# A change to a kernel

A Trainium2 kernel in raw Bass. Each change is traced through the code before it is run; then its result is given, and at the end why.

## The inputs

From the reference program:

~~~python
kernel_name = 'mk_rec_standalone_d1_rec_r8_0aeb01'
~~~

The reference program's inputs, by name, type and shape:

~~~text
r_group: int32 [512, 48]
L0_rec_person_embed: float32 [12501, 256]
L0_rec_first_embed: float32 [12500, 1]
L0_rec_p: float32 [256]
L0_rec_W1: float32 [256, 30]
L0_rec_b1: float32 [30]
L0_rec_W2: float32 [30, 1]
L0_rec_b2: float32 [1]
~~~

## The kernel

This version passes the check below. Lines that stand in the diff are not repeated here, as marked.

~~~python
import concourse.bass as bass
from concourse import mybir
from contextlib import ExitStack
def group_scores_program(nc, r_group, table, p, w1, b1, w2, b2, sum_rows, gate_rows, out):
    F32, I32 = mybir.dt.float32, mybir.dt.int32
    ALU, ACT, AX = mybir.AluOpType, mybir.ActivationFunctionType, mybir.AxisListType
    P = 128
    B, G = r_group.shape
    PERSONS, WIDTH = table.shape
    D = WIDTH - 2
    FIRSTS = PERSONS - 1
# ... lines 12 to 23 stand in the diff
    U = CH * QB
    SEGS = 3
    SEG = PAIRS // SEGS
    OB = 2 * QB
    GT = OB * G // P
    STEP_QUADS = 4
    STEP_B = STEP_QUADS * QB
    STEPS = B // STEP_B
    HALF_TILE = P // 2
    TILE_ROWS = B * G // P
    SOON = 2 * GT
# ... lines 35 to 48 stand in the diff
            return ctx.enter_context(nc.sbuf_tensor(name, shape, dt))
        def psum(name, shape):
            return ctx.enter_context(nc.psum_tensor(name, shape, F32))
        def sem(name):
            return ctx.enter_context(nc.semaphore(name))
        ident = sb("ident", [P, P])
# ... lines 55 to 61 stand in the diff
        raw_soon = sb("raw_soon", [P, SOON], I32)
        soon = sb("soon", [P, SOON])
        soon_neg = sb("soon_neg", [P, SOON])
        soon_idx = sb("soon_idx", [P, SOON], I32)
        raw_rows = sb("raw_rows", [IH, 2, P], I32)
        rows_in = sb("rows_in", [IH, 2, P])
        rows_neg = sb("rows_neg", [IH, 2, P])
        rows_of_persons = sb("rows_of_persons", [IH, 2, P])
        person_idx = sb("person_idx", [P, TILE_ROWS], I32)
        from_end = sb("from_end", [P, TILE_ROWS], I32)
        firsts_table = sb("firsts_table", [P, TILE_ROWS, 2])
        firsts = sb("firsts", [P, TILE_ROWS])
        group_of = sb("group_of", [P, GT, P])
        oct_of = sb("oct_of", [P, OCTS_BLOCK])
# ... lines 76 to 94 stand in the diff
        s_soon_idx, s_rows_ready, s_rowsT, s_idx = sem("s_soon_idx"), sem("s_rows_ready"), sem("s_rowsT"), sem("s_idx")
        s_gath_even = [sem("s_gath_even0"), sem("s_gath_even1")]
        s_gath_odd = [sem("s_gath_odd0"), sem("s_gath_odd1")]
        s_tabled = sem("s_tabled")
        s_firsts, s_by_oct = sem("s_firsts"), sem("s_by_oct")
        s_masks = sem("s_masks")
        s_members = sem("s_members")
        s_ringed = sem("s_ringed")
        s_first_seg = sem("s_first_seg")
        s_edve = sem("s_edve")
        s_eact = sem("s_eact")
# ... lines 106 to 125 stand in the diff
        def rows_of(slot, k0, nk):
            return pairs[:, slot, :, :, (k0 - 1) * RN:(k0 - 1 + nk) * RN].rearrange("p c b (k i) -> p (c b) k i", i=RN)
        def steps(eng, body):
            body(0)
            with eng.Fori(1, STEPS - 1) as n:
                body(n)
            body(STEPS - 1)
        def is_first(n):
            return isinstance(n, int) and n == 0
        def is_last(n):
            return isinstance(n, int) and n == STEPS - 1
        def quads_to(n, q):
            return STEP_QUADS * n + q + 1
        def rows_dve(n, q):
# ... lines 140 to 147 stand in the diff
            @block.sync
            def _(sp):
                flat = r_group.rearrange("b i -> (b i)")
                sp.dma_start(raw_soon[:, :], flat[0:SOON * P].rearrange("(j r) -> r j", r=P),
                             allow_slow_non_contiguous=True).then_inc(s_soon, 16)
                sp.dma_start(raw_rows[:, :, :], flat.rearrange("(h n r) -> n h r", h=2, r=P)).then_inc(s_rows, 16)
                sp.wait_ge(s_zero, 1)
                sp.dma_start(weights[:, :, 1:1 + HID], w1.rearrange("(c p) h -> p c h", p=P)).then_inc(s_const, 16)
                sp.dma_start(weights[:, :, 0:1], p.rearrange("(c p a) -> p c a", p=P, a=1),
# ... lines 157 to 198 stand in the diff
                sp.wait_ge(s_out, 16)
            @block.gpsimd
            def _(pool):
                def gather(o, tiles, done):
                    for j in tiles:
                        tile = GT * o + j
                        idx = (soon_idx if tile < SOON else person_idx)[:, tile:tile + 1]
                        nc.gpsimd.indirect_dma_start(
                            gathered[:, o % 2, j, :], None, table[:, :],
                            bass.IndirectOffsetOnAxis(ap=idx, axis=0)).then_inc(done[o % 2], 16)
                def gather_even(o):
                    gather(o, range(GT - 1), s_gath_even)
                def gather_odd(o):
                    gather(o, (GT - 1,), s_gath_odd)
                def multiply(n, q):
                    quad = STEP_QUADS * n + q
                    pool.wait_ge(s_ringed, quad + 1)
                    if quad >= 2:
# ... lines 217 to 227 stand in the diff
                                        base=0, pattern=[[-1, P]], channel_multiplier=1).then_inc(s_ident, 1)
                pool.wait_ge(s_soon_idx, 1)
# ... lines 230 to 241 stand in the diff
                nc.gpsimd.affine_select(out=oct_of[:, :], in_=oct_of[:, :], compare_op=ALU.is_ge, fill=0.0, base=0,
                                        pattern=[[-OB, OCTS_BLOCK]], channel_multiplier=1).then_inc(s_ident0, 1)
                pool.wait_ge(s_ident0, 3)
                nc.gpsimd.affine_select(out=groups8, in_=groups8, compare_op=ALU.is_ge, fill=0.0, base=G - 1,
# ... lines 246 to 259 stand in the diff
                def link(ins):
                    chain[0] += 1
                    ins.then_inc(s_chain, 1)
                    dve.wait_ge(s_chain, chain[0])
                def person_rows(idx, rows, neg, raw):
                    nc.vector.tensor_scalar(neg, raw, 0.0, None, ALU.is_lt)
                    link(nc.vector.tensor_scalar(rows, raw, float(PERSONS - 1), float(-PERSONS), ALU.min, ALU.max))
# ... lines 267 to 273 stand in the diff
                dve.wait_ge(s_rows, 16)
                link(nc.vector.tensor_copy(rows_in[:, :, :], raw_rows[:, :, :]))
                person_rows(rows_of_persons[:, :, :], rows_of_persons[:, :, :], rows_neg[:, :, :],
# ... lines 277 to 284 stand in the diff
                dve.wait_ge(s_const, 16 * (2 * QB + 4))
                link(nc.vector.tensor_reduce(out=w2_sum[:, :], in_=w2_all[:, :], axis=AX.X, op=ALU.add))
                link(nc.vector.tensor_scalar(w2_sum[:, :], w2_sum[:, :], 0.25, None, ALU.mult))
                nc.vector.scalar_tensor_tensor(out=bias2[:, :], in0=bias2[:, :], scalar=0.5, in1=w2_sum[:, :],
# ... lines 289 to 295 stand in the diff
                        dve.wait_ge(s_ringed, quads_to(n, q))
                        if not (is_first(n) and q < 2):
                            dve.wait_ge(s_score, quads_to(n, q - 2))
# ... lines 299 to 305 stand in the diff
                link(nc.vector.tensor_copy(firsts[:, :], firsts_table[:, :, 0]))
                nc.vector.copy_predicated(firsts[:, :], from_end[:, :], firsts_table[:, :, 1]).then_inc(s_firsts, 1)
                def pooled(g, num, sums, weight):
                    dve.wait_ge(s_exp, g + 1)
                    link(nc.vector.tensor_tensor_reduce(out=sums, in0=sums, in1=weight, scale=1.0, scalar=0.0,
                                                        op0=ALU.mult, op1=ALU.add, accum_out=num))
                for g in range(FG - 1):
                    pooled(g, stat[:, NUM, g:g + 1], all_sums[:, g, :], all_gates[:, g, :])
# ... lines 314 to 333 stand in the diff
                def transpose_quad(q, octs):
                    slot = q // 2
                    if q % 2 == 0:
                        pe.wait_ge(s_gath_even[slot], 16 * (GT - 1) * octs)
                        parts = ((0, 0, P, 0), (1, 0, HALF_TILE, P))
                    else:
                        pe.wait_ge(s_gath_odd[slot], 16 * octs)
                        parts = ((2, 0, P, HALF_TILE), (1, HALF_TILE, P, 0))
                    for c in range(CH):
                        for j, p0, p1, col in parts:
                            last = nc.tensor.transpose(members[:, q % 2, c * QB * G + col:c * QB * G + col + p1 - p0],
                                                       gathered[p0:p1, slot, j, c * P:(c + 1) * P], ident[p0:p1, p0:p1])
                    last.then_inc(s_members, 1)
                pe.wait_ge(s_rows_ready, 1)
                for k, rows in enumerate((rows_of_persons, rows_neg)):
                    for h in range(2):
                        last = nc.tensor.transpose(members[:, 1, (2 * k + h) * IH:(2 * k + h + 1) * IH], rows[:, h, :],
                                                   ident[0:IH, 0:IH])
                last.then_inc(s_rowsT, 1)
                transpose_quad(0, 1)
# ... lines 354 to 413 stand in the diff
                def ring_quad(n, q):
                    act.wait_ge(s_members, quads_to(n, q))
                    if q % 2:
                        slot, o = q // 2, 2 * n + q // 2
                        nc.scalar.copy(firsts_table[:, bass.ds(GT * o, GT), :], gathered[:, slot, :, D:D + 2]).then_inc(s_tabled, 1)
                    if not is_first(n):
                        act.wait_ge(s_edve, quads_to(n - 1, q))
# ... lines 421 to 431 stand in the diff
                                last = nc.scalar.activation(pairs[:, q % 2, c, t, col:col + G - 1 - a],
                                                            ringed[:, q, u, a + 1:G], ACT.Copy,
                                                            scale=ringed[:, q, u, a:a + 1])
                        col += G - 1 - a
                    last.then_inc(s_eact, 1)
                for q in range(2):
                    ring_quad(0, q)
# ... lines 439 to 450 stand in the diff
                    for q in range(STEP_QUADS):
# ... lines 452 to 459 stand in the diff
                            act.wait_ge(s_sumout[q], 16 * n)
# ... lines 461 to 490 stand in the diff
    import concourse.bacc as _bacc
    from concourse import mybir as _mybir
    from concourse.bass_utils import run_bass_kernel_spmd as _run
    nc = _bacc.Bacc("TRN2", target_bir_lowering=False, num_devices=1)
    person, first = _np.asarray(inputs['L0_rec_person_embed']), _np.asarray(inputs['L0_rec_first_embed'])
    laid_out = {'r_group': inputs['r_group'],
                'table': _np.concatenate([person, _np.concatenate([first, first[-1:]]),
                                          _np.concatenate([first[:1], first])], axis=1)}
    for name in _INS[3:]:
        laid_out[name] = inputs[name]
    arrays, args = {}, []
    for name, value in laid_out.items():
        a = _np.ascontiguousarray(value)
        arrays[f"in_{name}_dram"] = a
        args.append(nc.dram_tensor(f"in_{name}_dram", a.shape, _mybir.dt.from_np(a.dtype), kind="ExternalInput").ap())
    groups, members = inputs['r_group'].shape
    scratch = (groups, members * (members - 1) // 2)
    for name in ("sum_rows", "gate_rows"):
        args.append(nc.dram_tensor(name, scratch, _mybir.dt.float32, kind="Internal").ap())
    args.append(nc.dram_tensor("out_0_dram", (groups,), _mybir.dt.float32, kind="ExternalOutput").ap())
    group_scores_program(nc, *args)
    r = _run(nc, [arrays], core_ids=[0])
    return r.results[0]["out_0_dram"]
~~~

## The check

Each version is built for the chip and then run in the instruction-level simulator with its race detector on. The run must end, and the outputs must be finite and agree with the reference within bounds. A version can fail by a data race, a semaphore race, a deadlock, NaN or inf, wrong values, a read of memory that it has not written, or a refusal by the build. The simulator fills memory that was never written with NaN and refuses most reads of bytes that still belong to an earlier tile. The race detector takes semaphore waits and drains, with what follows from them, as order. Queue order serves between TensorE's matmuls and transposes, except in the row-tile case below; on another engine it does not order a compute instruction's write after an earlier compute instruction's read, whatever the distance. It also counts as data races, when nothing orders them, two engines on one PSUM bank and 32-partition quadrant, reads included; two matmuls from different row tiles of one tiling mode into one bank and quadrant; and two Pool instructions in which different Q7 cores both read or both write the same 16 partitions, the cores being counted from each operand's start partition. A wait on an engine's compute instruction covers its earlier compute instructions. Most reads of SBUF or PSUM bytes last written under another tensor's name are refused, padding included.

## Change 1, to the kernel above

~~~diff
--- before.py
+++ after.py
@@ -12,12 +12,15 @@
     HID = w1.shape[1]
     CH = D // P
     PAIRS = G * (G - 1) // 2
+    XH = 0
     HEADS = 2
-    RN = G - HEADS
-    ROWS = RN // 2 - 1
-    HALF = RN // 2
+    LEAD = XH + HEADS
+    RN = G - LEAD
+    ROWS = (RN - 1) // 2
+    HALF = RN // 2 if RN % 2 == 0 else 0
     HALF_AT = ROWS * RN
     HEADS_AT = HALF_AT + HALF
+    X_AT = HEADS_AT + sum(G - 1 - XH - a for a in range(HEADS))
     RING = G + ROWS
     QB = 4
     CT = P // QB
@@ -35,14 +38,21 @@
     SMALL = 2.0 ** -60
     ROWS_FIRST = -(-SEG // RN)
     ROWS_DVE = (16, 17, 16, 17)
-    ROWS_DVE_LAST = (16, 16, 16, 16)
+    ROWS_DVE_LAST = (15, 15, 15, 15)
     GATE_STRIDE = CT // QB
+    PQ = 2
+    GATE_ROWS = max(SEGS, STEP_QUADS)
+    QUARTER = SEG // QB
+    TAIL = SEGS * CT
+    EARLY_STEP = STEPS - 5
     FG = B // P
     LATE = P - STEP_B
+    LAST_ORDER = (0, 2, 1)
     OCTS_BLOCK = P // OB
     IH = TILE_ROWS // 2
     assert D == CH * P and PAIRS == SEGS * SEG and SEG <= 512 and GT * P == OB * G and 2 * QB * G == 3 * P and 1 + HID <= CT
-    assert STEPS * STEP_B == B and TILE_ROWS == STEPS * 2 * GT and HEADS_AT + 2 * G - 3 == PAIRS
+    assert STEPS * STEP_B == B and TILE_ROWS == STEPS * 2 * GT and X_AT + sum(G - 1 - a for a in range(XH)) == PAIRS
+    assert GATE_ROWS <= GATE_STRIDE and STEP_QUADS == 2 * PQ and 2 * SEG <= X_AT and SEG + QUARTER <= 512
     assert ROWS_FIRST < min(ROWS_DVE + ROWS_DVE_LAST) and max(ROWS_DVE + ROWS_DVE_LAST) < ROWS
     with ExitStack() as ctx:
         def sb(name, shape, dt=F32):
@@ -55,7 +65,8 @@
         spread = sb("spread", [P, P])
         weights = sb("weights", [P, CH, CT])
         bias1 = sb("bias1", [P, 1])
-        gate_w = sb("gate_w", [P, CT])
+        w2_col = sb("w2_col", [P, 1])
+        gate_w = sb("gate_w", [P, GATE_ROWS, CT])
         bias2 = sb("bias2", [P, 1])
         w2_all = sb("w2_all", [P, HID])
         w2_sum = sb("w2_sum", [P, 1])
@@ -76,19 +87,23 @@
         firsts_octs = sb("firsts_octs", [P, FG, OCTS_BLOCK])
         gathered = sb("gathered", [P, 2, GT, D + 2])
         ringed = sb("ringed", [P, STEP_QUADS, U, RING])
-        pairs = sb("pairs", [P, 2, CH, QB, PAIRS])
+        pairs = sb("pairs", [P, 2, CH, QB, X_AT])
         hidden = sb("hidden", [P, STEP_QUADS, PAIRS])
-        gates = sb("gates", [P, PAIRS])
+        gates = sb("gates", [P, 2, PQ, QUARTER])
         all_sums = sb("all_sums", [P, FG, PAIRS])
         all_gates = sb("all_gates", [P, FG, PAIRS])
-        last_sums = sb("last_sums", [P, PAIRS])
+        last_gates = sb("last_gates", [TAIL, SEG])
+        last_sums = sb("last_sums", [TAIL, SEG])
         stat = sb("stat", [P, 5, FG])
-        DEN, RDEN, NUM, FIRST, TOTAL = range(5)
-        last_stat = sb("last_stat", [P, 3])
-        total_last = sb("total_last", [P, FG])
+        DEN, NUM, RDEN, FIRST, TOTAL = range(5)
+        last_stat = sb("last_stat", [TAIL, 2])
+        last_rden = sb("last_rden", [P, 1])
         result = sb("result", [FG, P])
         members = psum("members", [P, 2, 512])
         score = psum("score", [P, 2, SEGS, 512])
+        gates_of = [score[:, h, 0:PQ, SEG:SEG + QUARTER] for h in range(2)]
+        last_gates_of = members[0:TAIL, 0, P:P + SEG]
+        last_ratio = members[:, 1, 3 * P:3 * P + 2]
         s_soon, s_rows, s_const, s_w2 = sem("s_soon"), sem("s_rows"), sem("s_const"), sem("s_w2")
         s_zero, s_ident0, s_ident = sem("s_zero"), sem("s_ident0"), sem("s_ident")
         s_scaled = sem("s_scaled")
@@ -106,20 +121,20 @@
         s_epool = sem("s_epool")
         s_score = sem("s_score")
         s_read = sem("s_read")
-        s_gates = sem("s_gates")
         s_gates_read = sem("s_gates_read")
         s_sumout = [sem(f"s_sumout{q}") for q in range(STEP_QUADS)]
-        s_gateout = sem("s_gateout")
+        s_gateout = [sem(f"s_gateout{h}") for h in range(2)]
         s_last_score = sem("s_last_score")
         s_last_hidden = sem("s_last_hidden")
         s_last_made = sem("s_last_made")
+        s_last_tanh = sem("s_last_tanh")
+        s_stat, s_last_stat, s_ratio = sem("s_stat"), sem("s_last_stat"), sem("s_ratio")
         s_early, s_late = sem("s_early"), sem("s_late")
         s_last_sums = sem("s_last_sums")
-        s_exp, s_total, s_last_total, s_totalT, s_res, s_chain, s_out = (sem("s_exp"), sem("s_total"), sem("s_last_total"),
-                                                                         sem("s_totalT"), sem("s_res"), sem("s_chain"),
-                                                                         sem("s_out"))
+        s_exp, s_total, s_totalT, s_res, s_chain, s_out = (sem("s_exp"), sem("s_total"), sem("s_totalT"), sem("s_res"),
+                                                           sem("s_chain"), sem("s_out"))
         def ring_from(q, k0, nk):
-            a = ringed[:, q, 0:1, HEADS + k0:HEADS + 1 + k0]
+            a = ringed[:, q, 0:1, LEAD + k0:LEAD + 1 + k0]
             return bass.AP(a.tensor, a.offset, [a.ap[0], [RING, U], [1, nk], [1, RN]])
         def repeated(ring, nk):
             return bass.AP(ring.tensor, ring.offset, [ring.ap[0], ring.ap[1], [0, nk], [1, RN]])
@@ -140,8 +155,8 @@
             return (ROWS_DVE_LAST if is_last(n) else ROWS_DVE)[q]
         def is_last_quad(n, q):
             return is_last(n) and q == STEP_QUADS - 1
-        def gate_set(n):
-            return 0 if is_last(n) else 1
+        def two_quads(n, h):
+            return 2 * n + h + 1
         def beyond(n, q):
             return is_last(n) and q >= STEP_QUADS
         with nc.Block() as block:
@@ -157,42 +172,55 @@
                              allow_slow_non_contiguous=True).then_inc(s_const, 16)
                 for t in range(QB):
                     sp.dma_start(bias1[CT * t + 1:CT * t + 1 + HID, :], b1.rearrange("(h a) -> h a", a=1)).then_inc(s_const, 16)
-                    sp.dma_start(gate_w[CT * t + 1:CT * t + 1 + HID, GATE_STRIDE * t:GATE_STRIDE * t + 1],
-                                 w2).then_inc(s_const, 16)
+                    sp.dma_start(w2_col[CT * t + 1:CT * t + 1 + HID, :], w2).then_inc(s_const, 16)
                 sp.dma_start(bias2[:, :], b2.rearrange("(a n) -> a n", a=1).broadcast_to([P, 1])).then_inc(s_const, 16)
                 sp.dma_start(w2_all[:, :], w2.rearrange("h a -> a h").broadcast_to([P, HID])).then_inc(s_const, 16)
                 def fetch_early(steps_done, done, pieces):
-                    sp.wait_ge(s_gateout, 16 * steps_done)
+                    for s in s_gateout:
+                        sp.wait_ge(s, 16 * PQ * SEGS * steps_done)
                     for s in s_sumout:
                         sp.wait_ge(s, 16 * steps_done)
                     for place, rows in pieces:
                         sp.dma_start(place, rows).then_inc(done, 16)
                 whole = P * (FG - 1)
+                def store_gates(n, h):
+                    sp.wait_ge(s_gates_read, two_quads(n, h))
+                    for qq in range(PQ):
+                        quad_rows = gate_rows[bass.ds(STEP_B * n + QB * (PQ * h + qq), QB), :]
+                        for s in range(SEGS):
+                            part = quad_rows[:, s * SEG:(s + 1) * SEG].rearrange("t (j w) -> j t w", w=QUARTER)
+                            sp.dma_start(part, gates[s:P:GATE_STRIDE, h, qq, :]).then_inc(s_gateout[h], 16)
                 def step(n):
                     for q in range(STEP_QUADS):
                         if is_last(n) and q == 1:
                             fetch_early(STEPS - 1, s_late, [(dst[0:LATE, FG - 1, :], rows[whole:whole + LATE, :])
                                                             for dst, rows in ((all_gates, gate_rows), (all_sums, sum_rows))])
                         if is_last_quad(n, q):
-                            sp.wait_ge(s_last_hidden, SEGS)
-                        else:
-                            sp.wait_ge(s_read, quads_to(n, q))
+                            for i, s in enumerate(LAST_ORDER):
+                                sp.wait_ge(s_last_hidden, i + 1)
+                                sp.dma_start(last_sums[CT * s + q:CT * (s + 1):GATE_STRIDE, :],
+                                             hidden[0:P:CT, q, s * SEG:(s + 1) * SEG]).then_inc(s_last_sums, 16)
+                            continue
+                        sp.wait_ge(s_read, quads_to(n, q))
                         if is_last(n):
-                            sp.dma_start(last_sums[CT * q:CT * (q + 1):GATE_STRIDE, :],
-                                         hidden[0:P:CT, q, :]).then_inc(s_last_sums, 16)
+                            for s in range(SEGS):
+                                sp.dma_start(last_sums[CT * s + q:CT * (s + 1):GATE_STRIDE, :],
+                                             hidden[0:P:CT, q, s * SEG:(s + 1) * SEG]).then_inc(s_last_sums, 16)
                         else:
                             sp.dma_start(sum_rows[bass.ds(STEP_B * n + QB * q, QB), :],
                                          hidden[0:P:CT, q, :]).then_inc(s_sumout[q], 16)
-                    if not is_last(n):
-                        sp.wait_ge(s_gates_read, n + 1)
-                        sp.dma_start(gate_rows[bass.ds(STEP_B * n, STEP_B), :],
-                                     gates[0:P:GATE_STRIDE, :]).then_inc(s_gateout, 16)
-                with sp.Fori(0, STEPS - 2) as n:
+                        if q == 0 and not is_first(n):
+                            store_gates(n - 1, 1)
+                        if q == 2 and not is_last(n):
+                            store_gates(n, 0)
+                step(0)
+                with sp.Fori(1, EARLY_STEP) as n:
                     step(n)
                 fetch_early(STEPS - P // STEP_B, s_early,
                             [(dst[:, 0:FG - 1, :], rows[0:whole, :].rearrange("(g p) w -> p g w", p=P))
                              for dst, rows in ((all_gates, gate_rows), (all_sums, sum_rows))])
-                step(STEPS - 2)
+                with sp.Fori(EARLY_STEP, STEPS - 1) as n:
+                    step(n)
                 step(STEPS - 1)
                 sp.wait_ge(s_res, 1)
                 sp.dma_start(out.rearrange("(g p) -> g p", p=P), result[:, :]).then_inc(s_out, 16)
@@ -217,11 +245,11 @@
                         pool.wait_ge(s_score, quad - 1)
                     k0 = rows_dve(n, q) + 1
                     nc.gpsimd.tensor_tensor(rows_of(q % 2, k0, ROWS + 1 - k0),
-                                            repeated(ringed[:, q, :, HEADS:G], ROWS + 1 - k0),
+                                            repeated(ringed[:, q, :, LEAD:G], ROWS + 1 - k0),
                                             ring_from(q, k0, ROWS + 1 - k0), ALU.mult)
                     half = pairs[:, q % 2, :, :, HALF_AT:HEADS_AT].rearrange("p c b i -> p (c b) i")
-                    nc.gpsimd.tensor_tensor(half, ringed[:, q, :, HEADS:HEADS + HALF],
-                                            ringed[:, q, :, HEADS + HALF:G], ALU.mult).then_inc(s_epool, 1)
+                    nc.gpsimd.tensor_tensor(half, ringed[:, q, :, LEAD:LEAD + HALF],
+                                            ringed[:, q, :, LEAD + HALF:G], ALU.mult).then_inc(s_epool, 1)
                 nc.gpsimd.memset(ident[:, :], 0.0).then_inc(s_ident0, 1)
                 pool.wait_ge(s_ident0, 1)
                 nc.gpsimd.affine_select(out=ident[:, :], in_=ident[:, :], compare_op=ALU.not_equal, fill=1.0,
@@ -230,12 +258,18 @@
                 for o in range(2):
                     gather_even(o)
                     gather_odd(o)
-                nc.gpsimd.memset(spread[:, :], 0.0)
+                for n in range(STEPS):
+                    for q in range(STEP_QUADS):
+                        multiply(n, q)
+                        o = 2 * n + (q + 1) // 2 + 1
+                        if n == 0 and q == 1:
+                            pool.wait_ge(s_idx, 1)
+                        if 2 <= o < 2 * STEPS:
+                            (gather_even if q % 2 else gather_odd)(o)
                 nc.gpsimd.memset(group_of[:, :, :], 1.0)
-                nc.gpsimd.memset(oct_of[:, :], 1.0).then_inc(s_ident0, 1)
+                nc.gpsimd.memset(oct_of[:, :], 1.0)
+                nc.gpsimd.memset(spread[:, :], 0.0).then_inc(s_ident0, 1)
                 pool.wait_ge(s_ident0, 2)
-                nc.gpsimd.affine_select(out=spread[:, :], in_=spread[:, :], compare_op=ALU.not_equal, fill=1.0,
-                                        base=GATE_STRIDE * LATE, pattern=[[-GATE_STRIDE, P]], channel_multiplier=1)
                 groups8 = group_of[:, :, :].rearrange("p j (o g) -> p j o g", g=OB)
                 nc.gpsimd.affine_select(out=groups8, in_=groups8, compare_op=ALU.is_ge, fill=0.0, base=0,
                                         pattern=[[P, GT], [0, OCTS_BLOCK], [-G, OB]], channel_multiplier=1)
@@ -246,14 +280,12 @@
                                         pattern=[[-P, GT], [0, OCTS_BLOCK], [G, OB]], channel_multiplier=-1)
                 nc.gpsimd.affine_select(out=oct_of[:, :], in_=oct_of[:, :], compare_op=ALU.is_ge, fill=0.0, base=OB - 1,
                                         pattern=[[OB, OCTS_BLOCK]], channel_multiplier=-1).then_inc(s_masks, 1)
-                for n in range(STEPS):
-                    for q in range(STEP_QUADS):
-                        multiply(n, q)
-                        o = 2 * n + (q + 1) // 2 + 1
-                        if n == 0 and q == 1:
-                            pool.wait_ge(s_idx, 1)
-                        if 2 <= o < 2 * STEPS:
-                            (gather_even if q % 2 else gather_odd)(o)
+                last_of = spread[:, LATE:P].rearrange("p (q t) -> p q t", t=QB)
+                for s in range(SEGS):
+                    nc.gpsimd.affine_select(out=last_of, in_=last_of, compare_op=ALU.not_equal, fill=1.0, base=-CT * s,
+                                            pattern=[[-1, STEP_QUADS], [-GATE_STRIDE, QB]],
+                                            channel_multiplier=1).then_inc(s_ident0, 1)
+                    pool.wait_ge(s_ident0, 4 + s)
             @block.vector
             def _(dve):
                 chain = [0]
@@ -267,7 +299,8 @@
                     return nc.vector.scalar_tensor_tensor(out=idx, in0=neg, scalar=float(PERSONS), in1=rows,
                                                           op0=ALU.mult, op1=ALU.add)
                 nc.vector.memset(bias1[:, :], 0.0)
-                nc.vector.memset(gate_w[:, :], 0.0)
+                nc.vector.memset(gate_w[:, :, :], 0.0)
+                nc.vector.memset(w2_col[:, :], 0.0)
                 nc.vector.memset(weights[:, :, :], 0.0).then_inc(s_zero, 1)
                 dve.wait_ge(s_soon, 16)
                 person_rows(soon_idx[:, :], soon[:, :], soon_neg[:, :], raw_soon[:, :]).then_inc(s_soon_idx, 1)
@@ -277,8 +310,7 @@
                             rows_in[:, :, :]).then_inc(s_rows_ready, 1)
                 nc.vector.memset(last_sums[:, :], 0.0)
                 nc.vector.memset(stat[:, NUM, :], 0.0)
-                nc.vector.memset(stat[:, DEN, :], 1.0)
-                nc.vector.memset(total_last[:, :], 0.0)
+                nc.vector.memset(stat[:, DEN, :], 0.0)
                 dve.wait_ge(s_rowsT, 1)
                 nc.vector.tensor_copy(person_idx[:, :], members[:, 1, 0:TILE_ROWS])
                 nc.vector.tensor_copy(from_end[:, :], members[:, 1, TILE_ROWS:2 * TILE_ROWS]).then_inc(s_idx, 1)
@@ -289,7 +321,12 @@
                                                op0=ALU.mult, op1=ALU.add)
                 nc.vector.tensor_scalar(weights[:, :, 0:1], weights[:, :, 0:1], SMALL, None, ALU.mult)
                 nc.vector.tensor_scalar(weights[:, :, 1:1 + HID], weights[:, :, 1:1 + HID], 0.5, None, ALU.mult)
-                nc.vector.tensor_scalar(gate_w[:, :], gate_w[:, :], 0.25, None, ALU.mult)
+                for t in range(QB):
+                    own = gate_w[CT * t:CT * (t + 1), 0:1, GATE_STRIDE * t:GATE_STRIDE * t + 1]
+                    own = bass.AP(own.tensor, own.offset, [own.ap[0], [CT + 1, GATE_ROWS]])
+                    one = w2_col[CT * t:CT * (t + 1), :]
+                    one = bass.AP(one.tensor, one.offset, [one.ap[0], [0, GATE_ROWS]])
+                    nc.vector.tensor_scalar(own, one, 0.25, None, ALU.mult)
                 nc.vector.tensor_scalar(bias1[:, :], bias1[:, :], 0.5, None, ALU.mult).then_inc(s_scaled, 1)
                 def step(n):
                     for q in range(STEP_QUADS):
@@ -299,7 +336,7 @@
                         here = members[:, q % 2, 0:U * G].rearrange("p (u i) -> p u i", i=G)
                         for k0, nk, done in ((1, ROWS_FIRST, s_first_seg),
                                              (1 + ROWS_FIRST, rows_dve(n, q) - ROWS_FIRST, s_edve)):
-                            nc.vector.tensor_tensor(rows_of(q % 2, k0, nk), repeated(here[:, :, HEADS:G], nk),
+                            nc.vector.tensor_tensor(rows_of(q % 2, k0, nk), repeated(here[:, :, LEAD:G], nk),
                                                     ring_from(q, k0, nk), ALU.mult).then_inc(done, 1)
                 steps(dve, step)
                 dve.wait_ge(s_tabled, 2 * STEPS)
@@ -314,20 +351,25 @@
                 pooled(FG - 1, stat[0:LATE, NUM, FG - 1:FG], all_sums[0:LATE, FG - 1, :], all_gates[0:LATE, FG - 1, :])
                 dve.wait_ge(s_masks, 1)
                 dve.wait_ge(s_by_oct, 1)
-                octs = members[:, 0, 0:FG * OCTS_BLOCK].rearrange("p (g o) -> p g o", g=FG)
+                octs = members[:, 1, 0:FG * OCTS_BLOCK].rearrange("p (g o) -> p g o", g=FG)
                 mask = oct_of[:, :]
                 mask = bass.AP(mask.tensor, mask.offset, [mask.ap[0], [0, FG], mask.ap[1]])
-                link(nc.vector.tensor_tensor(firsts_octs[:, :, :], octs, mask, ALU.mult))
-                nc.vector.tensor_reduce(out=stat[:, FIRST, :], in_=firsts_octs[:, :, :], axis=AX.X, op=ALU.add)
-                link(nc.vector.reciprocal(stat[:, RDEN, :], stat[:, DEN, :]))
-                link(nc.vector.scalar_tensor_tensor(out=stat[:, TOTAL, :], in0=stat[:, NUM, :], scalar=1.0 / SMALL,
-                                                    in1=stat[:, RDEN, :], op0=ALU.mult, op1=ALU.mult))
-                nc.vector.tensor_tensor(stat[:, TOTAL, :], stat[:, TOTAL, :], stat[:, FIRST, :], ALU.add).then_inc(s_total, 1)
-                dve.wait_ge(s_last_sums, 16 * STEP_QUADS)
-                pooled(FG, last_stat[:, 0:1], last_sums[:, :], gates[:, :])
-                link(nc.vector.reciprocal(last_stat[:, 2:3], last_stat[:, 1:2]))
-                nc.vector.scalar_tensor_tensor(out=total_last[:, FG - 1:FG], in0=last_stat[:, 0:1], scalar=1.0 / SMALL,
-                                               in1=last_stat[:, 2:3], op0=ALU.mult, op1=ALU.mult).then_inc(s_last_total, 1)
+                nc.vector.tensor_tensor(firsts_octs[:, :, :], octs, mask, ALU.mult).then_inc(s_stat, 1)
+                dve.wait_ge(s_stat, 1)
+                link(nc.vector.tensor_reduce(out=stat[:, FIRST, :], in_=firsts_octs[:, :, :], axis=AX.X, op=ALU.add))
+                link(nc.vector.tensor_scalar(stat[:, FIRST, :], stat[:, FIRST, :], SMALL, None, ALU.mult))
+                link(nc.vector.reciprocal(stat[:, RDEN, 0:FG - 1], stat[:, DEN, 0:FG - 1]))
+                link(nc.vector.tensor_tensor(stat[:, TOTAL, 0:FG - 1], stat[:, NUM, 0:FG - 1], stat[:, RDEN, 0:FG - 1], ALU.mult))
+                link(nc.vector.tensor_tensor(stat[:, TOTAL, 0:FG - 1], stat[:, TOTAL, 0:FG - 1], stat[:, FIRST, 0:FG - 1], ALU.add))
+                dve.wait_ge(s_last_sums, 16 * SEGS * STEP_QUADS)
+                dve.wait_ge(s_exp, FG + 1)
+                nc.vector.tensor_tensor_reduce(out=last_sums[:, :], in0=last_sums[:, :], in1=last_gates[:, :], scale=1.0,
+                                               scalar=0.0, op0=ALU.mult, op1=ALU.add,
+                                               accum_out=last_stat[:, 1:2]).then_inc(s_last_stat, 1)
+                dve.wait_ge(s_ratio, 1)
+                link(nc.vector.reciprocal(last_rden[:, :], last_ratio[:, 0:1]))
+                nc.vector.scalar_tensor_tensor(out=stat[:, TOTAL, FG - 1:FG], in0=last_ratio[:, 1:2], scalar=last_rden[:, :],
+                                               in1=stat[:, FIRST, FG - 1:FG], op0=ALU.mult, op1=ALU.add).then_inc(s_total, 1)
             @block.tensor
             def _(pe):
                 pe.wait_ge(s_ident, 1)
@@ -354,60 +396,82 @@
                 pe.wait_ge(s_idx, 1)
                 transpose_quad(1, 1)
                 pe.wait_ge(s_scaled, 1)
-                def make_gates(n, s):
-                    for q in range(STEP_QUADS):
-                        last = nc.tensor.matmul(score[CT * q:CT * (q + 1), gate_set(n), s, 0:SEG], gate_w[:, :],
-                                                hidden[:, q, s * SEG:(s + 1) * SEG], start=True, stop=True)
-                    return last
+                def make_gates(n, q):
+                    h, qq = q // PQ, q % PQ
+                    for s in range(SEGS):
+                        for j in range(QB):
+                            at = s * SEG + j * QUARTER
+                            nc.tensor.matmul(gates_of[h][CT * j:CT * (j + 1), qq, :], gate_w[:, s, :],
+                                             hidden[:, q, at:at + QUARTER], start=(s == 0), stop=(s == SEGS - 1))
+                def make_last_gates(q, s):
+                    return nc.tensor.matmul(last_gates_of[CT * s:CT * (s + 1), :], gate_w[:, q, :],
+                                            hidden[:, q, s * SEG:(s + 1) * SEG], start=(q == 0), stop=(q == STEP_QUADS - 1))
                 def make_scores(q, s):
+                    width = min(SEG, X_AT - s * SEG)
                     for c in range(CH):
                         for t in range(QB):
-                            last = nc.tensor.matmul(score[CT * t:CT * (t + 1), q % 2, s, 0:SEG], weights[:, c, :],
-                                                    pairs[:, q % 2, c, t, s * SEG:(s + 1) * SEG],
+                            last = nc.tensor.matmul(score[CT * t:CT * (t + 1), q % 2, s, 0:width], weights[:, c, :],
+                                                    pairs[:, q % 2, c, t, s * SEG:s * SEG + width],
                                                     start=(c == 0), stop=(c == CH - 1))
                     return last
+                def make_head_scores(q):
+                    col = X_AT - (SEGS - 1) * SEG
+                    for a in range(XH):
+                        for c in range(CH):
+                            for t in range(QB):
+                                nc.tensor.matmul(score[CT * t:CT * (t + 1), q % 2, SEGS - 1, col:col + G - 1 - a],
+                                                 scaled_w[:, q % 2, c, t, a, :], ringed[:, q, c * QB + t, a + 1:G],
+                                                 start=(c == 0), stop=(c == CH - 1))
+                        col += G - 1 - a
                 def step(n):
                     for q in range(STEP_QUADS):
-                        if q == 1:
-                            if not is_first(n):
-                                pe.wait_ge(s_gates_read, n)
-                        elif not (is_first(n) and q == 0):
+                        if not (is_first(n) and q < 2):
                             pe.wait_ge(s_read, quads_to(n, q - 2))
                         pe.wait_ge(s_first_seg, quads_to(n, q))
-                        scored = [make_scores(q, 0)]
+                        first = make_scores(q, 0)
+                        make_head_scores(q)
+                        if is_last_quad(n, q):
+                            first.then_inc(s_last_score, 1)
+                            for earlier in range(q):
+                                pe.wait_ge(s_read, quads_to(n, earlier))
+                                for s in range(SEGS):
+                                    make_last_gates(earlier, s)
+                            pe.wait_ge(s_epool, quads_to(n, q))
+                            pe.wait_ge(s_eact, quads_to(n, q))
+                            make_scores(q, 2).then_inc(s_last_score, 1)
+                            pe.wait_ge(s_edve, quads_to(n, q))
+                            make_scores(q, 1).then_inc(s_last_score, 1)
+                            continue
+                        if (q == 0 and not is_first(n)) or (q > 0 and not is_last(n)):
+                            before, bq = (n - 1, STEP_QUADS - 1) if q == 0 else (n, q - 1)
+                            pe.wait_ge(s_read, quads_to(before, bq))
+                            if bq % PQ == 0 and not is_first(before):
+                                pe.wait_ge(s_gates_read, two_quads(before, bq // PQ) - 2)
+                            make_gates(before, bq)
                         pe.wait_ge(s_edve, quads_to(n, q))
                         if not beyond(n, q + 2):
                             transpose_quad((q + 2) % STEP_QUADS, n + 1 if q < 2 else n + 2)
                         pe.wait_ge(s_epool, quads_to(n, q))
-                        scored.append(make_scores(q, 1))
+                        make_scores(q, 1)
                         pe.wait_ge(s_eact, quads_to(n, q))
-                        scored.append(make_scores(q, 2))
-                        if is_last_quad(n, q):
-                            for ins in scored:
-                                ins.then_inc(s_last_score, 1)
-                        else:
-                            scored[-1].then_inc(s_score, 1)
-                        if q == 0 and not is_first(n):
-                            pe.wait_ge(s_read, quads_to(n, -1))
-                            for s in range(SEGS):
-                                last = make_gates(n - 1, s)
-                            last.then_inc(s_gates, 1)
+                        make_scores(q, 2).then_inc(s_score, 1)
                 steps(pe, step)
                 pe.wait_ge(s_firsts, 1)
                 pe.wait_ge(s_masks, 1)
                 for j in range(GT):
-                    last = nc.tensor.matmul(members[:, 0, 0:2 * STEPS], group_of[:, j, :], firsts[:, j:TILE_ROWS:GT],
+                    last = nc.tensor.matmul(members[:, 1, 0:2 * STEPS], group_of[:, j, :], firsts[:, j:TILE_ROWS:GT],
                                             start=(j == 0), stop=(j == GT - 1))
                 last.then_inc(s_by_oct, 1)
-                pe.wait_ge(s_read, STEPS * STEP_QUADS - 1)
-                for s in range(SEGS):
-                    pe.wait_ge(s_last_hidden, s + 1)
-                    make_gates(STEPS - 1, s).then_inc(s_last_made, 1)
-                pe.wait_ge(s_ident, 1)
+                for i, s in enumerate(LAST_ORDER):
+                    pe.wait_ge(s_last_hidden, i + 1)
+                    make_last_gates(STEP_QUADS - 1, s).then_inc(s_last_made, 1)
+                pe.wait_ge(s_stat, 1)
+                nc.tensor.matmul(last_ratio, ident[:, :], stat[:, DEN:NUM + 1, FG - 1], start=True, stop=False)
+                pe.wait_ge(s_last_stat, 1)
+                pe.wait_ge(s_ident0, 6)
+                nc.tensor.matmul(last_ratio, spread[0:TAIL, :], last_stat[:, :], start=False, stop=True).then_inc(s_ratio, 1)
                 pe.wait_ge(s_total, 1)
-                nc.tensor.matmul(members[0:FG, 1, 0:P], stat[:, TOTAL, :], ident[:, :], start=True, stop=False)
-                pe.wait_ge(s_last_total, 1)
-                nc.tensor.matmul(members[0:FG, 1, 0:P], total_last[:, :], spread[:, :], start=False,
+                nc.tensor.matmul(members[0:FG, 1, 0:P], stat[:, TOTAL, :], ident[:, :], start=True,
                                  stop=True).then_inc(s_totalT, 1)
             @block.scalar
             def _(act):
@@ -421,11 +485,11 @@
                         act.wait_ge(s_epool, quads_to(n - 1, q))
                     here = members[:, q % 2, 0:U * G].rearrange("p (u i) -> p u i", i=G)
                     nc.scalar.copy(ringed[:, q, :, 0:G], here)
-                    nc.scalar.copy(ringed[:, q, :, G:RING], here[:, :, HEADS:HEADS + ROWS]).then_inc(s_ringed, 1)
+                    nc.scalar.copy(ringed[:, q, :, G:RING], here[:, :, LEAD:LEAD + ROWS]).then_inc(s_ringed, 1)
                 def head_rows(n, q):
                     act.wait_ge(s_ringed, quads_to(n, q))
                     col = HEADS_AT
-                    for a in range(HEADS):
+                    for a in range(XH, LEAD):
                         for c in range(CH):
                             for t in range(QB):
                                 u = c * QB + t
@@ -439,12 +503,10 @@
                 for q in range(2):
                     head_rows(0, q)
                 act.wait_ge(s_scaled, 1)
-                def read_gates(n):
+                def read_gates(n, h):
                     if not is_first(n):
-                        act.wait_ge(s_gateout, 16 * n)
-                    act.wait_ge(s_gates, n + 1)
-                    nc.scalar.activation(gates[:, :].rearrange("p (s w) -> p s w", s=SEGS), score[:, gate_set(n), :, 0:SEG],
-                                         ACT.Tanh, bias=bias2[:, :]).then_inc(s_gates_read, 1)
+                        act.wait_ge(s_gateout[h], 16 * PQ * SEGS * n)
+                    nc.scalar.activation(gates[:, h, :, :], gates_of[h], ACT.Tanh, bias=bias2[:, :]).then_inc(s_gates_read, 1)
                 def weigh(place, den):
                     nc.scalar.activation(place, place, ACT.Exp, scale=0.5, accum_out=den).then_inc(s_exp, 1)
                 def step(n):
@@ -452,8 +514,6 @@
                         after = (n, q + 2) if q < 2 else (n + 1, q - 2)
                         if not beyond(n, q + 2):
                             ring_quad(*after)
-                        if q == 0 and not is_first(n):
-                            read_gates(n - 1)
                         if is_last_quad(n, q):
                             continue
                         if not is_first(n):
@@ -461,30 +521,36 @@
                         act.wait_ge(s_score, quads_to(n, q))
                         nc.scalar.activation(hidden[:, q, :].rearrange("p (s w) -> p s w", s=SEGS),
                                              score[:, q % 2, :, 0:SEG], ACT.Tanh, bias=bias1[:, :]).then_inc(s_read, 1)
+                        if q == 0 and not is_first(n):
+                            read_gates(n - 1, 1)
+                        if q == 2 and not is_last(n):
+                            read_gates(n, 0)
                         if not beyond(n, q + 2):
                             head_rows(*after)
-                        if is_last(n) and q == 1:
-                            act.wait_ge(s_early, 32)
-                            weigh(all_gates[:, 0, :], stat[:, DEN, 0:1])
-                steps(act, step)
-                for g in range(1, FG - 1):
-                    weigh(all_gates[:, g, :], stat[:, DEN, g:g + 1])
+                step(0)
+                with act.Fori(1, STEPS - 3) as n:
+                    step(n)
+                for g in range(FG - 1):
+                    step(STEPS - 3 + g)
+                    if g == 0:
+                        act.wait_ge(s_early, 32)
+                    if g < FG - 2:
+                        weigh(all_gates[:, g, :], stat[:, DEN, g:g + 1])
+                act.wait_ge(s_sumout[STEP_QUADS - 1], 16 * (STEPS - 1))
+                for i, s in enumerate(LAST_ORDER):
+                    act.wait_ge(s_last_score, i + 1)
+                    nc.scalar.activation(hidden[:, STEP_QUADS - 1, s * SEG:(s + 1) * SEG], score[:, 1, s, 0:SEG], ACT.Tanh,
+                                         bias=bias1[:, :]).then_inc(s_last_hidden, 1)
+                    if i == 0:
+                        weigh(all_gates[:, FG - 2, :], stat[:, DEN, FG - 2:FG - 1])
+                act.wait_ge(s_last_made, SEGS)
+                nc.scalar.activation(last_gates[:, :], last_gates_of, ACT.Tanh, bias=bias2[0:TAIL, :]).then_inc(s_last_tanh, 1)
                 act.wait_ge(s_late, 32)
                 weigh(all_gates[0:LATE, FG - 1, :], stat[0:LATE, DEN, FG - 1:FG])
-                act.wait_ge(s_sumout[STEP_QUADS - 1], 16 * (STEPS - 1))
-                for s in range(SEGS):
-                    act.wait_ge(s_last_score, s + 1)
-                    nc.scalar.activation(hidden[:, STEP_QUADS - 1, s * SEG:(s + 1) * SEG], score[:, 1, s, 0:SEG], ACT.Tanh,
-                                         bias=bias1[:, :]).then_inc(s_last_hidden, 1)
-                act.wait_ge(s_gateout, 16 * (STEPS - 1))
-                for s in range(SEGS):
-                    act.wait_ge(s_last_made, s + 1)
-                    nc.scalar.activation(gates[:, s * SEG:(s + 1) * SEG], score[:, gate_set(STEPS - 1), s, 0:SEG],
-                                         ACT.Tanh, bias=bias2[:, :]).then_inc(s_gates_read, 1)
-                act.wait_ge(s_gates_read, STEPS - 1 + SEGS)
-                weigh(gates[:, :], last_stat[:, 1:2])
+                act.wait_ge(s_last_tanh, 1)
+                weigh(last_gates[:, :], last_stat[:, 0:1])
                 act.wait_ge(s_totalT, 1)
-                nc.scalar.activation(result[:, :], members[0:FG, 1, 0:P], ACT.Tanh, scale=0.5).then_inc(s_res, 1)
+                nc.scalar.activation(result[:, :], members[0:FG, 1, 0:P], ACT.Tanh, scale=0.5 / SMALL).then_inc(s_res, 1)
 _INS = ['r_group', 'L0_rec_person_embed', 'L0_rec_first_embed', 'L0_rec_p', 'L0_rec_W1', 'L0_rec_b1', 'L0_rec_W2', 'L0_rec_b2']
 def kernel(**inputs):
     import numpy as _np
~~~

### Trace

1. Hunks in order.
 - Constants: XH=0, LEAD, RN, ROWS, HALF and X_AT; ROWS_DVE_LAST drops to 15; PQ, QUARTER, TAIL, EARLY_STEP and LAST_ORDER are new.
 - SBUF: `w2_col`, `gate_w` with 4 rows, `pairs` of width X_AT, small `gates`, `last_gates` and `last_sums` of TAIL partitions.
 - PSUM: `gates_of[h]` now lies inside `score`; `last_gates_of` and `last_ratio` lie inside `members`.
 - Semaphores: `s_gates` and `s_last_total` go; `s_gateout` becomes two; `s_last_tanh`, `s_stat`, `s_last_stat` and `s_ratio` are new.
 - SP: `store_gates` per half step and new loop splits.
 - Pool: masks move after the multiplies, with a new `spread` build.
 - DVE: `gate_w` is built through a diagonal pattern; the tail changes.
 - PE: `make_gates` per quad, `make_last_gates`, an empty `make_head_scores`, changed waits; the old `pe.wait_ge(s_gates_read, n)` at q == 1 is removed.
 - ACT: `read_gates(n, h)`, new loop splits and tail.

2. Shapes. 2·QB·G = 3·128 gives G=48, so PAIRS=1128, SEG=376 and GT=3. `members` [.., 512] holds U·G with CH=2, U=8. RN=46, ROWS=45//2=22, HALF=23, HALF_AT=1012, HEADS_AT=1035, X_AT=1035+47+46=1128. QUARTER=94 and 376+94=470 ≤ 512. ROWS_FIRST=9 < 15. `step(STEPS - 3 + g)` for g in range(FG-1) has to end at STEPS-1, so FG=4, B=512, STEPS=32. Every assert holds. With XH=0 the undefined `scaled_w` is never evaluated.

3. Gate layout. `own` starts at (row 0, column 8t) with step CT+1=33, so it names (s, 8t+s). Output partition 32j+8t+s then holds group t, segment s, quarter j. `gates[s:P:8]` visits 16 partitions in (j, t) order, and `"t (j w) -> j t w"` orders DRAM the same way. The element counts agree: 16·94 = 4·4·94. The two sides have ranks 2 and 3; the printed lines do not show whether the builder objects, so this stays a small risk.

4. Accumulation bits. For gates, `start=(s == 0)` clears bank (h, qq) in quadrant j, then s=1 and s=2 add. No other matmul of that bank comes between them in PE order. Score groups finish their c loop before gates begin. Cleared bits leave the data intact, so a finished gate in columns 376..469 keeps its value when a later score matmul starts in the same bank. Values are safe under this sharing; access timing is a separate question.

5. Can SP and ACT deadlock over the gates? `s_gates_read` reaches 2n+1 at (n,0) and 2n+2 at (n,1), and `store_gates` waits on exactly those. Each store adds 16·2·3=96 to its own semaphore. `read_gates(n,h)` waits for 96n, which step n-1 supplied. The early fetch wants 96·24 and SP has by then issued steps 0..26. The late fetch wants 96·31, and (30,1) is stored at q==0 of step 31, before the fetch at q==1. The counts close.

6. Pool masks. `s_ident0` goes 1 (ident memset), 2 (spread memset), 3 (the oct_of select), then 4, 5, 6 with a wait after each. PE waits for 6 before using `spread`. Closed.

7. Who touches the banks of `gates_of[1]`, which are score (1,0) and (1,1)? ACT reads them in `read_gates(n - 1, 1)`, issued at iteration (n,0) after the tanh of (n,0). That tanh waits `s_score` ≥ 4n+1, which covers PE's `make_gates(n-1,3)`, so production before reading is ordered.

8. Is that read ordered before PE's next write there? Take n=5. PE ends (5,0) with `make_scores(q, 2).then_inc(s_score, 1)`, value 21. At (5,1) it runs `pe.wait_ge(s_read, quads_to(n, q - 2))`, which is s_read ≥ 20: the tanh of (4,3). Next comes `s_first_seg` ≥ 22, then `make_scores(1, 0)` writes score[.., 1, 0, 0:376], bank (1,0). ACT increments `s_read` to 21 at the tanh of (5,0) and only afterwards issues `read_gates(4, 1)`. The s_read ≥ 20 wait therefore does not cover this read.

9. Could DVE carry the order through `s_first_seg` 22? DVE at (5,1) waits `s_ringed` ≥ 22 and `s_score` ≥ 20. Ring (5,1) is produced by ACT at iteration (4,3), before iteration (5,0). `s_score` 20 is PE's own. No path from `read_gates(4,1)` arrives.

10. Could the new `s_gates_read` wait close it? It stands at bq%PQ==0, inside (5,1) after seg 0 has been issued, and asks `two_quads(5, 0) - 2` = 9, which is `read_gates(4,0)`. The read in question raises the count to 10. PE asks for 10 only at (5,3). The s_read ≥ 22 wait at (5,2) would cover the read, but that is after all of (5,1). After seg 0, the seg 1 write of (5,1) into bank (1,1) has only s_read ≥ 21, that `s_gates_read` ≥ 9, `s_edve`, gather counts and `s_epool` before it. Pool's (5,1) waits `s_ringed` 22 and `s_score` 20. That write is unordered as well.

11. The other half behaves alike. `read_gates(5,0)` reads banks (0,0) and (0,1) after the tanh of (5,2), s_read 23. PE at (6,0) waits s_read ≥ 23, then writes bank (0,0). Its waits at (5,3) ask at most s_read 23, plus `s_eact` for (5,3), made at ACT iteration (5,1). Ring (6,0) precedes the tanh of (5,2). Nothing orders this pair either.

12. Do disjoint columns excuse it? The scores use 0..375 and the gates 376..469, but all four quadrants of one 2 KiB bank are shared. The Trainium skill's PSUM page says a TensorE write and a ScalarE read in one bank and quadrant collide even at disjoint columns, and semaphores must guard by bank and quadrant. The overlap is realistic: PE can start (5,1) right after s_score 21, just as ACT begins the tanh of (5,0) and then the gate read. The removed q==1 wait was what kept gate reading ahead of the scores.

13. Remaining places. `last_gates_of` uses members bank 0, whose ring reads are over. `last_ratio` in bank 1 waits `s_stat`, which covers DVE's read of octs. The first ratio matmul reads DEN of column FG-1; `s_last_stat` comes only after it, but ordering for DEN runs through `s_stat`, since DVE's `pooled(FG - 1, ...)` waited on `s_exp` before that. SBUF is dominated by pairs 72192, hidden, sums and gates 3·18048, ringed 8960 and gathered 6192 bytes, well inside the limit.

14. Weighing. The rank difference in the gate store is a minor build risk. The missing order between `read_gates` and the following `make_scores` into the same bank is present on every schedule, first in step 1 (or at the step 0 to step 1 crossing). The forecast is a PSUM bank conflict reported as a data race.

Verdict before the run: it fails with a data race (chance of passing: 7 in 100).

### Result

The version failed with a data race.

~~~text
PsumBankConflict: PSUM bank conflict (core 0): PE WRITE(score) and the earlier Activation READ(score) both use PSUM bank 2, partitions 0-31, and nothing orders them: the earlier instruction is Activation instruction #80 and engine PE is only synchronized with Activation instructions through #79.
Prior Instruction I-2308 : ACT Activation out=[dt.float32@gates_set:[[376, 128], [1, 188]]] in=[dt.float32@score_set+376:[[3072, 128], [512, 2], [1, 94]], dt.float32@bias2_set:[[1, 128], [1, 1]], 1, 0] func=ActivationFunctionType.Tanh  update:S[s_gates_read]++1
Current Instruction I-1825 :  PE Matmult wait:S[s_first_seg]>=R[PE_tmp_1822] out=[dt.float32@score_set:[[3072, 32], [1, 376]]] in=[dt.float32@pairs_set:[[18048, 128], [1, 376]], dt.float32@weights_set:[[64, 128], [1, 32]]] start_tensor_calc=True stop_tensor_calc=False tile_size=(128, 32) tile_position=(0, 0) 
~~~

## Trying a fix

Step 11 found this pair: Activation #80, the 188-column gate read from `score_set+376`, is `read_gates(n, 0)` on bank 2, behind tanh #79. PE's I-1825 is the next step's first score write. Steps 8 to 10 find the twin. Both need a gate-read wait before seg 0.

~~~diff
--- before.py
+++ after.py
@@ -428,4 +428,6 @@
                         if not (is_first(n) and q < 2):
                             pe.wait_ge(s_read, quads_to(n, q - 2))
+                        if q < PQ and not is_first(n):
+                            pe.wait_ge(s_gates_read, two_quads(n, q) - 2)
                         pe.wait_ge(s_first_seg, quads_to(n, q))
                         first = make_scores(q, 0)
@@ -446,6 +448,4 @@
                             before, bq = (n - 1, STEP_QUADS - 1) if q == 0 else (n, q - 1)
                             pe.wait_ge(s_read, quads_to(before, bq))
-                            if bq % PQ == 0 and not is_first(before):
-                                pe.wait_ge(s_gates_read, two_quads(before, bq // PQ) - 2)
                             make_gates(before, bq)
                         pe.wait_ge(s_edve, quads_to(n, q))
~~~

The waits ask 2n-1 at (n,0) and 2n at (n,1), exactly the previous step's two gate reads, before any bank they use is written; they also cover the later `make_gates` waits removed. ACT needs only scores PE has already finished and stores SP has already issued, so no cycle appears, the last step asking 62 included. The risk left is a second fault, in the new tail or the gate store's unequal ranks, which the stopped run could have hidden. Chance of passing: 77 in 100.

The patched version passed the check.

The run confirms that the two gate-read waits close the reported pair and that no second fault shows; the patched version was not run on a chip. It cures the fault in both slots. It gives up the overlap of the gate read with the next segment 0 scores in that slot. The forecast's "ACT needs only scores PE has already finished" is too narrow: `ring_quad` also waits on `s_members`, `s_edve` and `s_epool`. The removal of the later waits was not tested alone.

## Why change 1 failed

The deciding rule comes from the check's statement and the Trainium skill's PSUM page: two engines on one bank and quadrant need order, even at disjoint columns. Before the change the loop's gates lay in slot 1, and `pe.wait_ge(s_gates_read, n)` at q == 1 protected them; slot 0 held gates only in the tail.

On a chip an overlap raises `PSUM_COLLISION` and corrupts reads; how often these two overlap is not run.

The trace in hindsight. The forecast was right, by the true cause. Steps 8 to 10 decided it for slot 1; step 11 covers slot 0, the half the message names, worked there at (6,0) with `s_read` 23 where the run stopped likely at (1,0) with 3. Step 3's rank doubt is settled: the failing version reached the simulator, so the build did not refuse that store. Step 5's counts hold in the patched version, which passed with them unchanged.

To carry over. When a second result is placed in spare columns of a PSUM bank another engine also reads, check that each later TensorE write to the same bank and quadrant is ordered after the last read before it, by a wait that counts that read or a later compute instruction or drain of the reading engine, directly or through another engine's wait; a wait that counts only an earlier instruction of the reading engine does not order it.
